# A change to a kernel

A Trainium2 kernel in raw Bass. Each change is traced through the code before it is run; then its result is given, and at the end why.

## The inputs

From the reference program:

~~~python
kernel_name = 'mk_adaln_ffn_d2_seqx_r8_7a10b1'
~~~

The reference program's inputs, by name, type and shape:

~~~text
x: float32 [128, 32, 128]
cond_8: float32 [128, 8]
L0_cond_W_base: float32 [128, 128]
L0_cond_b_base: float32 [128]
L0_cond_As: float32 [8, 16, 128]
L0_cond_Bs: float32 [8, 128, 16]
L0_ffn_weight: float32 [128, 128]
L0_ffn_gamma: float32 [128]
L0_ffn_beta: float32 [128]
L1_cond_skill_gate: float32 [8, 128, 512]
L1_cond_skill_up: float32 [8, 128, 512]
L1_cond_skill_down: float32 [8, 512, 128]
L1_cond_shared_gate: float32 [128, 512]
L1_cond_shared_up: float32 [128, 512]
L1_cond_shared_down: float32 [512, 128]
L1_ffn_w_gate: float32 [384, 128]
L1_ffn_w_up: float32 [384, 128]
L1_ffn_w_down: float32 [128, 384]
~~~

## The kernel

This version passes the check below. Parts that the changes do not touch are left out, as marked.

~~~python
from contextlib import ExitStack
import concourse.bass as bass
from concourse import mybir
F32 = mybir.dt.float32
F32R = mybir.dt.float32r
BF16 = mybir.dt.bfloat16
I32 = mybir.dt.int32
I16 = mybir.dt.int16
U16 = mybir.dt.uint16
U32 = mybir.dt.uint32
ALU = mybir.AluOpType
ACT = mybir.ActivationFunctionType
X = mybir.AxisListType.X
XY = mybir.AxisListType.XY
ADD, SUB, MUL = ALU.add, ALU.subtract, ALU.mult
T = 32
E = 8
SL = 8
NT = 39
NM = 36
NSLOT = SL * NT
XR = 4
DW = 136
RM = 12582912.0
J0 = 2
class Waits:
    def __init__(self, e):
        self.e, self.passed = e, {}
    def wait_ge(self, sem, n):
        if n > self.passed.get(sem.name, 0):
            self.e.wait_ge(sem, n)
            self.passed[sem.name] = n
def program(nc, x, cond, Wb, bb, As, Bs, fw, gamma, beta, sg, su, sd, hg, hu, hd, wg, wu, wd, out):
    ctx = ExitStack()
    with ctx:
        base = 16512
        off = [base]
        def at(name, shape, dt, o=None):
            n = 2 if dt in (BF16, I16, U16) else 4
            for d in shape[1:]:
                n *= d
            n = (n + 31) // 32 * 32
            if o is None:
                o = off[0]
                off[0] += n
            assert o + n <= 229344, (name, o + n)
            return nc.alloc_sbuf_tensor_at(name, shape, dt, offset=o)
        def sem(name):
            return ctx.enter_context(nc.semaphore(name))
        ps = ctx.enter_context(nc.psum_tensor("ps", [128, 4096], F32))
        bank = [ps[:, 512 * i:512 * i + 512] for i in range(8)]
        X1 = at("X1", [128, T, 128], F32)
        WT = at("WT", [128, 2, 2, 512], F32R, base)
        identF = at("identF", [128, 128], F32)
        WQ = at("WQ", [128, 9, 128], F32)
        S = at("S", [128, 192], F32)
# ... lines 57 to 61 left out
        WD = at("WD", [128, 2, E * 512], F32R)
        Wr = at("Wr", [128, 3, 2, 2, 512], F32R)
        RX = off[0]
        XT = at("XT", [128, 2, T, 128], F32R)
        C = at("C", [128, T * DW], F32)
        RH = off[0]
# ... lines 68 to 71 left out
        RQ = off[0]
# ... lines 73 to 75 left out
        RS = off[0]
        SHh = [at(f"SHh{m}", [128, 512], F32R) for m in range(2)]
        SHl = [at(f"SHl{m}", [128, 512], F32R) for m in range(2)]
        SD = at("SD", [128, 2, 512], F32R)
# ... lines 80 to 86 left out
        xTh = at("xTh", [128, 3, 512], F32R)
        xTl = at("xTl", [128, 3, 512], F32R)
        hs = at("hs", [128, 2, 512], F32)
# ... lines 90 to 112 left out
        ST = at("ST", [128, 2, 8], F32)
        KC = at("KC", [128, 8], F32)
        assert off[0] <= RH
        off[0] = RH
        wst = at("wst", [128, 4, 2, 512], F32R)
        WbTh = at("WbTh", [128, 128], F32R)
        WbTl = at("WbTl", [128, 128], F32R)
        AsTh = at("AsTh", [128, 128], F32R)
        AsTl = at("AsTl", [128, 128], F32R)
        BT = at("BT", [128, 128], F32)
# ... lines 123 to 126 left out
        xnT = at("xnT", [128, T * 128], F32, RQ)
# ... lines 128 to 131 left out
        U = at("U", [128, 3, 4096], F32, R1 + 49152)
        G = at("G", [128, 3, 4096], F32, RH)
        tS = at("tS", [128, 4, 1024], F32, R1)
        U_i = at("U_i", [128, 3, 4096], I16, R1)
        UA = at("UA", [128, 12, 1024], I16, R1 + 16384)
# ... lines 137 to 140 left out
        xscr = nc.dram_tensor("xscr", (128, T * 128), F32, kind="Internal").ap()
        wscr = nc.dram_tensor("wscr", (E * 128, 2048), F32, kind="Internal").ap()
        s_cond, s_as, s_wb, s_bs = sem("s_cond"), sem("s_as"), sem("s_wb"), sem("s_bs")
        s_x = [sem(f"s_x{i}") for i in range(5)]
        s_rows, s_fw, s_wq = sem("s_rows"), sem("s_fw"), sem("s_wq")
        s_stg = [sem(f"s_stg{i}") for i in range(8)]
        s_wst = [sem(f"s_wst{i}") for i in range(4)]
        s_wr = [sem(f"s_wr{i}") for i in range(3)]
        s_wz = [sem(f"s_wz{i}") for i in range(NT - NM)]
        s_xs = [sem(f"s_xs{i}") for i in range(2)]
        s_xr, s_ob = sem("s_xr"), sem("s_ob")
        k_const, d_const = sem("k_const"), sem("d_const")
        p_xt, p_wt, p_rows, p_hid, p_z, p_var, p_rst, p_route, p_w2 = (
            sem(n) for n in ("p_xt", "p_wt", "p_rows", "p_hid", "p_z", "p_var", "p_rst", "p_route", "p_w2"))
        a_exp, a_xh, a_wt, a_rows, a_sq, a_zg, a_beta, a_whi = (
            sem(n) for n in ("a_exp", "a_xh", "a_wt", "a_rows", "a_sq", "a_zg", "a_beta", "a_whi"))
        d_xl, d_wt, d_rows, d_hid, d_var, d_xn, d_mx1 = (
            sem(n) for n in ("d_xl", "d_wt", "d_rows", "d_hid", "d_var", "d_xn", "d_mx1"))
        d_rt, d_w2, d_hot, d_absw, d_place, d_parts, d_tern, d_ord, d_et = (
            sem(n) for n in ("d_rt", "d_w2", "d_hot", "d_absw", "d_place", "d_parts", "d_tern", "d_ord", "d_et"))
        k_tab, d_tab, p_tab = sem("k_tab"), sem("d_tab"), sem("p_tab")
        k_wlo, k_rst = sem("k_wlo"), sem("k_rst")
# ... lines 163 to 181 left out
        QSC, XSC, XIV, XPQ = 1, 2, 3, 4
        GSC, GIV, GIX, GPQ, GPR, USC, UIV, UIX = range(5, 13)
        YSC, YIV, YIX, OUS, OUR, OSC, ORC, OIX = range(13, 21)
        RMC, ONE = S4[:, 36:37], S4[0:1, 40:41]
        A0, A1, AZ, AV, AR = (bank[0], bank[1]), bank[2], bank[3], bank[4], (bank[5], bank[7])
        BG, BU, BY, BX = (bank[0], bank[1]), (bank[2], bank[3]), (bank[4], bank[5]), (bank[6], bank[7])
        NG, NR, HK = 2 * E, 2 * E + 3, 4 * J0
        IOTA, PART, TRI0, IDENT, TRI, CTR, HALVES, MEAN, PLACES = 3, 4, 5, 6, 7, 8, 9, 10, 11
        SPLITS = (0, 2, 2, 3, 3, 2, 2, 2, 0, 3, 0, 0)
        LARGEST = {10: 0, 12: 1, 14: 2, 18: 3, 22: 4, 26: 5, 30: 6, 33: 7}
        WDS = {8: (0,), 10: (1, 2), 11: (3, 4)}
        WTURN = (20, 22, 24)
        WHY = "made from the slots' rows alone"
        def on_pool(m):
            return m < 4 or (HK <= m <= 29 and m % 2 == 0)
        def low_at(m):
            return (k_shl if on_pool(m) else d_shl), sum(on_pool(x) == on_pool(m) for x in range(m + 1))
        def cols(j):
            return slice(512 * j, 512 * j + 512)
        def both(A, b=0):
            return A[:, 2 * b:2 * b + 2, :].rearrange("p u n -> p (u n)")
        def wide_c(A):
            return A.rearrange("p (t b) -> p t b", t=4)
        def group(j):
            return C[:, 4 * DW * j:4 * DW * (j + 1)].rearrange("p (t b) -> p t b", t=4)[:, :, 0:128]
        def spot(r):
            return C[:, bass.ds(r, T, step=DW)]
        def place(n):
            return (n if n < HK else n + 2) % 4
        def half(q, h):
            return slice(256 * (q % 2) + 128 * h, 256 * (q % 2) + 128 * h + 128)
        def pair(i):
            return i % 2 if i < NM else 1
        def x_half(a, j):
            return XT[:, a, 4 * j:4 * j + 4, :].rearrange("p t b -> p (t b)")
        SX, IX, SU, IU, SG_, IG, SGQ, S2, I2, S3, I3, SXQ, SGR, TMP, MXC, MXG, MXU, MX2, MX3, RC = range(44, 64)
        GM, UM, G2M, OM = 66, 78, 90, 104
        def col(k):
            return S[:, k:k + 1]
        def slot(s):
            return ps[:, 1024 * s:1024 * s + 1024]
        def sloti(s):
            return slot(s).bitcast(I32)
        def pc(p):
            return slice(1024 * p, 1024 * p + 1024)
        HALF = {"": slice(0, 1024), "a": slice(0, 512), "b": slice(512, 1024)}
        ORDER = [(q, jp) for jp in range(4) for q in range(3)]
        PIECE = [4 * q + jp for q, jp in ORDER]
        POOLED = (3, 6, 9)
# ... lines 231 to 233 left out
        PE_ORDER = "u0 u1 gt u2 gsp u3 u4 u5 u6 u7 u8 u9 u10 u11 ut usp".split()
        ACT_ORDER = ("e0 e1 e2 q0 e3 s0 e4 q1 e5 s1 q2 e6 s2 e7 s3 e8 q4 e9 s4 e10 q5 e11 s5 q7 s6 q8 s7 q10 s8 A4 s9 A7 "
                     "s10 q11 A2 s11a A10 s11b A5 A1 A9 A8 A3 A6 A0 Q0 Q1 Q2 Q3 Q4 Q5 Q6 Q7 Q8 Q9 Q10 A11 Q11").split()
        DVE_ORDER = ("gtop gsc r2 r1 r3 r0 y0 m0 r5 r4 y1 r6 m1 y2 r8 r7 r9 y4 r10 r11 um y5 utop m2 usc m4 y7 m3 m5 y8 m7 "
                     "m6 m8 y10 m10 y11b y11a m9 m11a m11b").split()
        POOL_ORDER = "q6 t0 q3 t1 t2 q9 t3 t4 y3 t5 t6 t7 y6 t8 t9 t10 y9 t11a t11b v0 v1 v2 v3 v4 v5 v6 v7 v8 v9 v10 v11".split()
        OF = {0: 2, 1: 3, 2: 2, 4: 3, 5: 2, 7: 1, 8: 3, 10: 2, 11: 0}
        def nth(order, step):
            return sum(k[0] == step[0] and k[1:2].isdigit() for k in order[:order.index(step) + 1])
        def pooled_nth(step):
            return sum(k[0] == step[0] and int(k[1:]) in POOLED for k in POOL_ORDER[:POOL_ORDER.index(step) + 1] if k[1:].isdigit())
        def part(j, a_, b_):
            return ps[:, 1536 * (j % 2):1536 * (j % 2) + 1536].bitcast(I32).rearrange("p (q n) -> p q n", q=3)[:, :, 128 * a_:128 * b_]
        PARTS = [(0, 1, 2, 3, 4), (0, 2, 4)] + 6 * [(0, 4)]
        OPARTS = [sum(len(x) - 1 for x in PARTS[:j + 1]) for j in range(8)]
        def o_part(j, t):
            return (OPARTS[j - 1] if j else 0) + sum(x <= t for x in PARTS[j][:-1])
        def home(j, t):
            return bank[0 if (j, t // 2) == (7, 1) else 6 + j % 2]
        block = ctx.enter_context(nc.Block())
        @block.tensor
        def _(e):
            w = Waits(e)
            def turn(o_, i_):
                return e.transpose(o_, i_, identF[:, :])
            def mm(o_, l, r, start=True, stop=True):
                return e.matmul(o_, l, r, start=start, stop=stop, skip_group_check=True)
            def busy(k, B, w_, x_):
                for _ in range(k):
                    mm(B, w_, x_)
            def turn_max(k, B, src):
                w.wait_ge(d_col, k + 1)
                turn(B[0:1, 0:128], src).then_inc(p_max, 1)
            def spread_max(k, B):
                w.wait_ge(d_top, k + 1)
                mm(B[:, 128:129], ONE.broadcast_to([1, 128]), S4[0:1, 41 + k:42 + k]).then_inc(p_max, 1)
            w.wait_ge(d_w2, 1)
            w.wait_ge(k_const, IDENT)
            turn(bank[6][:, 384:512], w2r[:, :]).then_inc(p_w2, 1)
            def hidden(i):
                b = i % 3
                w.wait_ge(a_xh, i + 1)
                w.wait_ge(d_wt, 1)
                if i >= 1:
                    w.wait_ge(d_hid, i)
                mm(A1, AsTh[:, :], xTh[:, b, :], True, False)
                mm(A1, AsTl[:, :], xTh[:, b, :], False, False)
                w.wait_ge(d_xl, i + 1)
                mm(A1, AsTh[:, :], xTl[:, b, :], False, True).then_inc(p_hid, 1)
            for n in range(12):
                i = n
                if i < 8:
                    w.wait_ge(s_x[0 if i == 0 else (i + 2) // 2], 16)
                    if i >= 2:
                        w.wait_ge(d_xl, i - 1)
                    for t in range(4):
                        last = turn(A0[i % 2][:, 128 * t:128 * t + 128], X1[:, 4 * i + t, :])
                    last.then_inc(p_xt, 1)
                if n == 0:
                    w.wait_ge(s_as, 16)
                    turn(bank[7][:, 128:256], asr[:, :]).then_inc(p_wt, 1)
                if n == 1:
                    w.wait_ge(s_wb, 16)
                    w.wait_ge(k_const, CTR)
                    mm(bank[5][:, 0:128], wbr[:, :], ctr[:, :]).then_inc(p_wt, 1)
                if n == 2:
# ... lines 300 to 302 left out
                    for k in range(3):
                        last = mm(AZ[:, k:k + 1], grow[0:1, k, :], ONE)
                    last.then_inc(p_rows, 1)
                    w.wait_ge(s_bs, 16)
                    mm(AV[:, 0:128], bsr[:, :], ctr[:, :]).then_inc(p_rows, 1)
                    w.wait_ge(d_rows, 2)
                    mm(AZ[:, 8:9], ctr[:, :], S[:, 143:144]).then_inc(p_rows, 1)
                i = n - 2
                if 0 <= i < 8:
                    b = i % 3
                    w.wait_ge(a_wt, 2)
                    w.wait_ge(a_rows, 2)
                    if i >= 1:
                        w.wait_ge(a_zg, i)
                    mm(AZ, WbTh[:, :], xTh[:, b, :], True, False)
                    w.wait_ge(d_wt, 2)
                    mm(AZ, WbTl[:, :], xTh[:, b, :], False, False)
                    mm(AZ, WbTh[:, :], xTl[:, b, :], False, False)
                    w.wait_ge(d_hid, i + 1)
                    mm(AZ, BT[:, :], hs[:, i % 2, :], False, True).then_inc(p_z, 1)
                if n == 1:
                    w.wait_ge(d_hot, 1)
                    w.wait_ge(k_const, TRI)
                    mm(bank[6][:, 0:8], tri[:, :], S[:, 64:72])
                    mm(bank[6][:, 8:16], ones[:, :], S[:, 64:72]).then_inc(p_route, 1)
                if n == 4:
                    w.wait_ge(d_absw, 1)
                    mm(bank[6][:, 16:17], ones[:, :], S[:, 10:11]).then_inc(p_route, 1)
                if n == 6:
                    w.wait_ge(d_place, 2)
                    mm(bank[6][0:1, 0:NSLOT], bcF[:, :], Pm[:, :]).then_inc(p_route, 1)
                if n == 8:
                    w.wait_ge(d_parts, 2)
                    w.wait_ge(d_ord, 1)
                    mm(bank[6][:, 18:20], ones[:, :], S[:, 46:48])
                    turn(bank[6][:, 384:512], tpos[:, :]).then_inc(p_route, 1)
                if n != 2 and 0 <= n - 1 < 8:
                    hidden(n - 1)
                i = n - 2
                if 0 <= i < 8:
                    w.wait_ge(a_sq, i + 1)
# ... lines 344 to 346 left out
                    for t in range(4):
                        last = mm(AV[:, t:t + 1], sq[:, i % 2, 128 * t:128 * t + 128], KC[:, 4:5])
                    last.then_inc(p_var, 1)
                i = n - 3
                if 0 <= i < 8:
                    w.wait_ge(k_rst, i + 1)
                    w.wait_ge(d_rows, 3)
                    if i >= 2:
                        w.wait_ge(d_xn, i - 1)
                    for t in range(4):
                        last = mm(AR[i % 2][:, 128 * t:128 * t + 128], ST[:, i % 2, 4 + t:5 + t].broadcast_to([128, 128]), identF[:, :])
                    last.then_inc(p_rst, 1)
            w.wait_ge(a_zg, 8)
            busy(12, bank[2], WbTh[:, :], xTh[:, 0, :])
            turn_max(0, bank[6], S[:, 180:181])
# ... lines 362 to 364 left out
            def shared_up(n):
                j, q, b = n // 4, n % 4, n % 2
                ws = slice(128 * q, 128 * q + 128)
                w.wait_ge(d_xt, j + 1)
                w.wait_ge(k_wlo, NR)
                if n >= 2:
                    w.wait_ge(a_sg, n - 1)
# ... lines 372 to 374 left out
                mm(BG[b], SHl[0][:, ws], x_half(0, j), False, False)
                mm(BG[b], SHh[0][:, ws], x_half(1, j), False, True).then_inc(p_sg, 1)
                if n >= 2:
                    w.wait_ge(d_sh, n - 1)
# ... lines 379 to 381 left out
            def shared_down(m):
                j, q = m // 4, m % 4
                k = 0 if j < J0 else j % 2
                ws = slice(128 * q, 128 * q + 128)
                w.wait_ge(*low_at(m))
                if q == 0 and j == 1:
                    w.wait_ge(a_sy, 1)
                if q == 0 and j >= 4:
                    w.wait_ge(d_sy, j - 3)
                mm(BY[k], SD[:, 0, ws], Hh[:, m % 4, :], q == 0, False)
                mm(BY[k], SD[:, 1, ws], Hh[:, m % 4, :], False, False)
                mm(BY[k], SD[:, 0, ws], Hl[:, m % 4, :], False, q == 3).then_inc(p_sd, 1)
# ... lines 394 to 436 left out
            def down(i):
                b = pair(i)
                w.wait_ge(a_wt2, i + 1)
                Z = BY[b][:, 0:256]
# ... lines 441 to 503 left out
            def products(m, k, s):
                q, jp = ORDER[k]
                wh, wl = WFh[:, 3 * m + q, :], WFl[:, 3 * m + q, :]
                for h in range(2):
                    j, B = 2 * jp + h, bank[2 * s + h]
                    w.wait_ge(*((k_xch, j) if j else (a_xch, 1)))
                    mm(B, wh, XCh[:, cols(j)], True, False)
                    mm(B, wl, XCh[:, cols(j)], False, False)
                    w.wait_ge(*((k_xcl, j // 2) if j in (3, 5, 7) else (d_xcl, (1, 2, 3, 0, 4, 0, 5)[j])))
                    last = mm(B, wh, XCl[:, cols(j)], False, True)
                return last
# ... lines 515 to 557 left out
        def _(e):
            w = Waits(e)
            def cp(o_, i_):
                return e.tensor_copy(o_, i_)
            def tt(o_, a, b, op):
                return e.tensor_tensor(o_, a, b, op)
            def ts(o_, a, s1, s2, op0, op1=ALU.bypass):
                return e.tensor_scalar(o_, a, s1, s2, op0, op1)
            def stt(o_, a, s, b, op0, op1):
                return e.scalar_tensor_tensor(out=o_, in0=a, scalar=s, in1=b, op0=op0, op1=op1)
            def red(o_, i_, op, absv=False):
                return e.tensor_reduce(o_, i_, X, op, apply_absolute_value=absv)
            def low(o_, a, hi):
                return tt(o_, a, hi.bitcast(F32), SUB)
            def top(k, B):
                w.wait_ge(p_max, 2 * k + 1)
                red(S4[0:1, 41 + k:42 + k], B[0:1, 0:128], ALU.max).then_inc(d_top, 1)
            routed = 0
            def step(ins):
                nonlocal routed
                ins.then_inc(d_rt, 1)
                routed += 1
                return routed
# ... lines 581 to 595 left out
            n_max = step(e.max(S[:, 24:32], S[:, 16:24]))
            def narrow(i):
                b = i % 3
                w.wait_ge(a_xh, i + 1)
                if i >= 3:
                    w.wait_ge(p_z, i - 2)
                low(xTl[:, b, :], A0[i % 2], xTh[:, b, :]).then_inc(d_xl, 1)
            def hidden(i):
                w.wait_ge(p_hid, i + 1)
                w.wait_ge(d_w2, 2)
                if i >= 2:
                    w.wait_ge(p_z, i - 1)
                tt(hs[:, i % 2, :].rearrange("p (t b) -> p t b", t=4), A1.rearrange("p (t b) -> p t b", t=4),
                   w2T[:, :].rearrange("p (a b) -> p a b", a=1).broadcast_to([128, 4, 128]), MUL).then_inc(d_hid, 1)
            for n in range(12):
                if n < 8:
                    narrow(n)
                if n == 0:
                    w.wait_ge(a_wt, 1)
                    low(AsTl[:, :], bank[7][:, 128:256], AsTh[:, :]).then_inc(d_wt, 1)
                    w.wait_ge(d_rt, n_max)
                    n_i = step(e.max_index(sidx[:, :], S[:, 24:32], S[:, 16:24]))
# ... lines 618 to 637 left out
                if n == 2:
                    hidden(1)
                    w.wait_ge(p_rows, 1)
                    cp(S[:, 8:10], AZ[:, 0:2]).then_inc(d_rows, 1)
                    cp(S[:, 143:144], AZ[:, 2:3]).then_inc(d_rows, 1)
                    w.wait_ge(a_rows, 2)
                    w.wait_ge(d_rows, 1)
                    tt(KC[:, 6:7], KC[:, 5:6], S[:, 8:9], MUL).then_inc(d_rows, 1)
                    w.wait_ge(p_route, 1)
                    step(cp(S[:, 72:80], bank[6][:, 0:8]))
                    n_ = step(ts(S[:, 80:88], bank[6][:, 8:16], 1.0 / SL, 0.5 - 0.5 / SL, MUL, ADD))
                    w.wait_ge(s_fw, 16)
                    red(S[:, 10:11], fwr[:, :], ADD, True).then_inc(d_absw, 1)
                    w.wait_ge(d_rt, n_)
                    n_ = step(ts(S[:, 80:88], S[:, 80:88], RM, RM, ADD, SUB))
                    w.wait_ge(d_rt, n_)
                    n_ = step(cp(S[:, 88:96], S[:, 80:88]))
                    for i in (1, 2):
                        w.wait_ge(d_rt, n_)
                        n_ = step(tt(S[:, 88 + i:89 + i], S[:, 87 + i:88 + i], S[:, 88 + i:89 + i], ADD))
                if n == 3:
                    w.wait_ge(d_rt, n_)
                    n_ = step(tt(S[:, 95:96], S[:, 94:95], S[:, 95:96], ADD))
                    w.wait_ge(d_rt, n_)
                    n_off = step(tt(S[:, 96:104], S[:, 88:96], S[:, 80:88], SUB))
                    step(cp(etF[0:1, NT:NT + 1], S[0:1, 95:96]))
                    n_et = step(ts(etF[:, 0:NT], iof[0:1, 0:NT], S[0:1, 88:89], None, ALU.is_ge))
                    hidden(2)
                    w.wait_ge(d_rt, n_off)
                    n_off = step(stt(S[:, 96:104], S[:, 96:104], float(SL), S[:, 72:80], MUL, ADD))
                def tile_of(i):
                    nonlocal n_et
                    w.wait_ge(d_rt, n_et)
                    n_et = step(stt(etF[:, 0:NT], iof[0:1, 0:NT], S[0:1, 88 + i:89 + i], etF[:, 0:NT], ALU.is_ge, ADD))
                if n == 4:
                    tile_of(1)
                    w.wait_ge(d_rt, n_off)
                    n_off = step(tt(S[:, 48:56], S[:, 48:56], S[:, 96:104], MUL))
                    hidden(3)
                if n in (5, 6, 7, 8):
                    if n == 5:
                        w.wait_ge(k_const, PART)
                        cp(bcF[:, :], bcI[:, :]).then_inc(d_place, 1)
                        w.wait_ge(d_rt, n_tmp)
                        stt(Pm[:, :], iof[:, :], S[:, 43:44], tmpP[:, :], ALU.is_equal, ADD).then_inc(d_place, 1)
                        w.wait_ge(p_route, 2)
                        n_ = step(ts(S[:, 44:45], bank[6][:, 16:17], 0.7 / 16384, None, MUL))
                    if n == 6:
                        w.wait_ge(d_rt, n_)
                        n_7 = step(tt(tsc[:, :], tpos[:, :], tneg[:, :], ADD))
                        step(tt(tpos[:, :], tpos[:, :], tneg[:, :], SUB))
                        w.wait_ge(d_rt, n_7)
                        red(S[:, 46:47], tsc[:, :], ADD).then_inc(d_parts, 1)
                    if n == 7:
                        w.wait_ge(p_route, 3)
                        cp(ordI[:, :], bank[6][0:1, 0:NSLOT]).then_inc(d_ord, 1)
                    hidden(n - 1)
                if n == 9:
                    w.wait_ge(p_route, 4)
                    n_ = step(ts(S[:, 140:141], bank[6][:, 18:19], 1.0, None, ALU.max))
                    cp(tern[:, :], bank[6][:, 384:512]).then_inc(d_tern, 1)
                    w.wait_ge(d_rt, n_)
                    n_ = step(e.reciprocal(S[:, 141:142], S[:, 140:141]))
                i = n - 4
                if 0 <= i < 8:
                    w.wait_ge(a_beta, i + 1)
                    red(S[:, 184 + i:185 + i], xnT[:, cols(i)], ALU.max, True).then_inc(d_mx1, 1)
                if n == 4:
                    tile_of(2)
                    w.wait_ge(d_rt, n_off)
# ... lines 708 to 760 left out
            def shared_hidden(n):
                w.wait_ge(p_su, n + 1)
                w.wait_ge(a_sg, n + 1)
                if 4 <= n < HK:
                    w.wait_ge(*low_at(n - 4))
                if n >= HK + 4:
                    w.wait_ge(*low_at(n - 4))
                tt(HbS[:, place(n), :], Gb[:, n % 2, :], BU[n % 2], MUL).then_inc(d_sh, 1)
            def shared_low(m):
                w.wait_ge(a_shh, m + 1)
                low(Hl[:, m % 4, :], HbS[:, place(m), :], Hh[:, m % 4, :]).then_inc(d_shl, 1)
            for j in range(13):
# ... lines 773 to 792 left out
                n = j - 4
                if 0 <= n < HK:
                    if n == 0:
                        for k in range(4):
                            w.wait_ge(s_wst[k], 64)
                    shared_hidden(n)
                if 1 <= n <= HK and not on_pool(n - 1):
                    shared_low(n - 1)
            w.wait_ge(d_et, 1)
            tiles = e.value_load(etI[0:1, 0, NT:NT + 1], min_val=0, max_val=NT * 512)
            def hidden_of(i):
                w.wait_ge(p_eu, i + 1)
                if i:
                    w.wait_ge(d_ehl, i)
                w.wait_ge(a_eg, i + 1)
                tt(both(HbS), both(Gb), ps[:, 1024:2048], MUL).then_inc(d_eh, 1)
            def low_of(i):
                w.wait_ge(a_ehh, i + 1)
                low(both(Hl, pair(i)), both(HbS), both(Hh, pair(i))).then_inc(d_ehl, 1)
# ... lines 812 to 826 left out
            def wide(c):
                return c.rearrange("p (q a) -> p q a", a=1).broadcast_to([128, 36, 32])
# ... lines 829 to 893 left out
            def c_low(j):
                if j not in (3, 5, 7):
                    w.wait_ge(*((k_xch, j) if j else (a_xch, 1)))
                    low(XCl[:, cols(j)], C_i[:, cols(j)], XCh[:, cols(j)]).then_inc(d_xcl, 1)
            def largest(k, D, m, there):
                p = PIECE[k]
                w.wait_ge(there, k + 1)
                return red(S[:, m + p:m + p + 1], D[:, pc(p)], ALU.max, True)
            def scale(sc, iv, mx, k):
                w.wait_ge(d_sc, XPQ)
                ts(col(sc), mx, col(SXQ), 1e-12, MUL, ALU.max).then_inc(d_sc, 1)
                w.wait_ge(d_sc, k)
                e.reciprocal(col(iv), col(sc)).then_inc(d_sc, 1)
                w.wait_ge(d_sc, k + 1)
                tt(col(iv), col(iv), col(SX), MUL).then_inc(d_sc, 1)
# ... lines 909 to 1000 left out
        def _(e):
            w = Waits(e)
            def do(o_, i_, func=ACT.Copy, **kw):
                return e.activation(o_, i_, func, **kw)
# ... lines 1005 to 1013 left out
            def down_high(k):
                w.wait_ge(s_stg[k], 64 if k < 3 else 48)
                do(WD[:, 0, cols(k)], wdr[:, k, :]).then_inc(a_wdh, 1)
            for n in range(12):
                if n < 8:
                    w.wait_ge(p_xt, n + 1)
                    if n >= 3:
                        w.wait_ge(p_z, n - 2)
                    do(xTh[:, n % 3, :], A0[n % 2]).then_inc(a_xh, 1)
                if n == 0:
                    w.wait_ge(p_wt, 1)
                    do(AsTh[:, :], bank[7][:, 128:256]).then_inc(a_wt, 1)
                if n == 1:
                    w.wait_ge(p_wt, 2)
                    do(WbTh[:, :], bank[5][:, 0:128]).then_inc(a_wt, 1)
                i = n - 4
                if 0 <= i < 8:
                    w.wait_ge(d_xn, i + 1)
                    do(xnT[:, cols(i)], xnT[:, cols(i)], ACT.Identity, bias=S[:, 9:10]).then_inc(a_beta, 1)
                if n == 2:
                    w.wait_ge(p_rows, 2)
                    do(BT[:, :], AV[:, 0:128]).then_inc(a_rows, 1)
                    w.wait_ge(p_rows, 3)
                    do(KC[:, 5:6], AZ[:, 8:9]).then_inc(a_rows, 1)
                i = n - 2
                if 0 <= i < 8:
                    w.wait_ge(p_z, i + 1)
                    if i >= 2:
                        w.wait_ge(p_var, i - 1)
                    do(sq[:, i % 2, :], AZ, ACT.Square, bias=KC[:, 5:6]).then_inc(a_sq, 1)
                    w.wait_ge(d_rows, 3)
                    do(xnT[:, cols(i)], AZ, ACT.Identity, scale=S[:, 8:9], bias=KC[:, 6:7]).then_inc(a_zg, 1)
                for _ in range(SPLITS[n]):
                    b = split % 8
                    w.wait_ge(s_stg[b], 16 * (split // 8 + 1))
                    if 4 <= split < NG:
                        w.wait_ge(s_wst[split % 4], 16 * (split // 4))
                    hi = wst[:, split % 4, 0, :] if split < NG else SHh[split - NG][:, :] if split < NR - 1 else SD[:, 0, :]
                    do(hi, stg[:, b, :]).then_inc(a_whi, 1)
                    split += 1
                for k in WDS.get(n, ()):
                    down_high(k)
            do(S[:, 11:12], S[:, 13:14], ACT.Gelu_apprx_tanh)
            def shared_gelu(n):
                w.wait_ge(p_sg, n + 1)
                if n >= 2:
                    w.wait_ge(d_sh, n - 1)
                do(Gb[:, n % 2, :], BG[n % 2], ACT.Gelu_apprx_tanh).then_inc(a_sg, 1)
            def shared_high(m):
                w.wait_ge(d_sh, m + 1)
                if 4 <= m < HK or m >= HK + 4:
                    w.wait_ge(p_sd, m - 3)
                do(Hh[:, m % 4, :], HbS[:, place(m), :]).then_inc(a_shh, 1)
            def shared_sum(m):
                w.wait_ge(p_sd, m + 1)
                w.wait_ge(k_zero, 1)
                do(group(m // 4), wide_c(BY[0])).then_inc(a_sy, 1)
            for j in range(14):
                if j < 8:
                    w.wait_ge(d_sc, QSC)
                    do(xnT[:, cols(j)], xnT[:, cols(j)], ACT.Identity, scale=S[:, 183:184], bias=RMC).then_inc(a_q, 1)
                if 3 <= j < 11:
                    i = j - 3
                    w.wait_ge(p_x1t, i + 1)
                    w.wait_ge(k_wlo, NR)
                    do(x_half(0, i), bank[5 + i % 3]).then_inc(a_xt, 1)
                    if i < 3:
                        down_high(5 + i)
                n = j - 4
                if n == 0:
                    for k in range(4):
                        w.wait_ge(s_wst[k], 64)
                if 0 <= n < HK:
                    shared_gelu(n)
                if 1 <= n <= HK:
# ... lines 1089 to 1093 left out
            def gelu_of(i):
                w.wait_ge(p_eg, i + 1)
                w.wait_ge(*((d_eh, i) if i else (d_sh, HK)))
                do(both(Gb), ps[:, 0:1024], ACT.Gelu_apprx_tanh).then_inc(a_eg, 1)
            def high_of(i):
                w.wait_ge(d_eh, i + 1)
                w.wait_ge(*((p_ed, i - 1) if i >= 2 else (p_sd, 2 * i + 6)))
                do(both(Hh, pair(i)), both(HbS)).then_inc(a_ehh, 1)
            def down_weights(i):
                at_ = nc.values_load_multi_w_load_instructions(
                    etI[0:1, 0, i:i + 1], engines=(mybir.EngineType.Activation,), min_val=0, max_val=7 * 512,
                    skip_runtime_bounds_check_because=WHY)[1][0]
                if i < 2:
                    w.wait_ge(p_x1t, 4 * i + 4)
                    w.wait_ge(s_xs[i], 64)
                    w.wait_ge(a_wdh, E)
                    w.wait_ge(k_wdl, E)
                else:
                    w.wait_ge(p_ed, i - 1)
                do(WT[:, i % 2, :, :], WD[:, :, bass.ds(at_, 512)]).then_inc(a_wt2, 1)
# ... lines 1114 to 1146 left out
            def c_round(j):
                if j % 2 == 0:
                    w.wait_ge(d_sc, XIV)
                    do(wide_c(C_i[:, cols(j)]), group(j), ACT.Identity, scale=col(IX)).then_inc(a_ci, 1)
                if j == 0:
                    w.wait_ge(a_ci, 1)
                    do(XCh[:, cols(j)], C_i[:, cols(j)]).then_inc(a_xch, 1)
# ... lines 1154 to 1198 left out
        def _(e):
            w = Waits(e)
            def ts(o_, a, s1, s2, op0=MUL, op1=ADD):
                return e.tensor_scalar(o_, a, s1, s2, op0, op1)
            def low(o_, a, hi):
                return e.tensor_tensor(o_, a, hi.bitcast(F32), SUB)
# ... lines 1205 to 1214 left out
            w.wait_ge(k_const, IDENT)
            ts(ctr[:, :], identF[:, :], 1.0, -1.0 / 128).then_inc(k_const, 1)
            e.memset(KC[:, 0:4], -0.5).then_inc(k_const, 1)
            e.memset(KC[:, 4:5], 1.0 / 128).then_inc(k_const, 1)
            e.iota(vint[:, :], pattern=[[0, NT + 1], [1, SL]], base=128, channel_multiplier=0).then_inc(k_const, 1)
            split = 0
            for n in range(12):
                i = n - 2
                if 0 <= i < 8:
                    w.wait_ge(d_var, i + 1)
                    w.wait_ge(k_const, HALVES)
                    if i >= 2:
                        w.wait_ge(p_rst, i - 1)
                    e.tensor_tensor(ST[:, i % 2, 4:8], ST[:, i % 2, 0:4], KC[:, 0:4], ALU.pow).then_inc(k_rst, 1)
                for _ in range(SPLITS[n]):
                    hi, lo = ((wst[:, split % 4, 0, :], wst[:, split % 4, 1, :]) if split < NG else
                              (SHh[split - NG][:, :], SHl[split - NG][:, :]) if split < NR - 1 else (SD[:, 0, :], SD[:, 1, :]))
                    w.wait_ge(a_whi, split + 1)
                    low(lo, stg[:, split % 8, :], hi).then_inc(k_wlo, 1)
                    split += 1
            w.wait_ge(k_const, PLACES)
# ... lines 1236 to 1241 left out
            def down_low(k):
                w.wait_ge(a_wdh, k + 1)
                low(WD[:, 1, cols(k)], wdr[:, k, :], WD[:, 0, cols(k)]).then_inc(k_wdl, 1)
            for k in range(5):
                down_low(k)
# ... lines 1247 to 1249 left out
            def shared_low(m):
                w.wait_ge(a_shh, m + 1)
                low(Hl[:, m % 4, :], HbS[:, place(m), :], Hh[:, m % 4, :]).then_inc(k_shl, 1)
# ... lines 1253 to 1286 left out
            def c_low(j):
                if j % 2:
                    w.wait_ge(d_sc, XIV)
                    ts(wide_c(C_i[:, cols(j)]), group(j), col(IX), 0.0).then_inc(k_ci, 1)
                if j:
                    w.wait_ge(*((k_ci, j // 2 + 1) if j % 2 else (a_ci, j // 2 + 1)))
                    ts(XCh[:, cols(j)], C_i[:, cols(j)], 1.0, 0.0).then_inc(k_xch, 1)
                if j in (3, 5, 7):
                    ts(group(j), wide_c(C_i[:, cols(j)]), 1.0, 0.0).then_inc(k_cf, 1)
                    w.wait_ge(k_xch, j)
                    w.wait_ge(k_cf, j // 2)
                    low(wide_c(XCl[:, cols(j)]), group(j), wide_c(XCh[:, cols(j)])).then_inc(k_xcl, 1)
# ... lines 1299 to 1335 left out
        def _(e):
            w = Waits(e)
            for k, (a_, b_) in enumerate(((0, 4), (4, 8), (8, 16), (16, 24), (24, 32))):
                e.dma_start(X1[:, a_:b_, :], x[:, a_:b_, :]).then_inc(s_x[k], 16)
            for k, v in enumerate((gamma, beta, bb)):
                e.dma_start(grow[0:1, k, :], v.rearrange("(a n) -> a n", a=1)).then_inc(s_rows, 16)
            def staged(n):
                if n < NG:
                    e.dma_start(stg[:, n % 8, :], (sg, su)[n % 2][n // 2]).then_inc(s_stg[n % 8], 16)
                elif n < NR - 1:
                    e.dma_start(stg[:, n % 8, :], (hg, hu)[n - NG]).then_inc(s_stg[n % 8], 16)
                else:
                    e.dma_start(stg[:, n % 8, :].rearrange("p (c h) -> p c h", c=4),
                                hd.rearrange("(c p) h -> p c h", p=128)).then_inc(s_stg[n % 8], 16)
# ... lines 1350 to 1353 left out
            for n in range(NR):
                w.wait_ge(k_wlo, n + 1)
                if n < NG:
                    e.dma_start(wscr[128 * (n // 2):128 * (n // 2) + 128, 1024 * (n % 2):1024 * (n % 2) + 1024],
                                wst[:, n % 4, :, :].bitcast(F32).rearrange("p a h -> p (a h)")).then_inc(s_wst[n % 4], 16)
                if n + 8 < NR:
                    staged(n + 8)
                for k in {11: (0,), 12: (1,), 13: (2,), 14: (3,), 15: (4, 5, 6, 7)}.get(n, ()):
# ... lines 1362 to 1367 left out
            def load_tile(i, done):
                w.wait_ge(d_et, 1)
                row = e.value_load(etI[0:1, 1, i:i + 1], min_val=0, max_val=7 * 128)
                for k in range(4):
                    w.wait_ge(s_wst[k], 64)
                if i in (0, 1):
                    w.wait_ge(k_wdl, E)
                if i >= 3:
                    w.wait_ge(p_eu, i - 2)
                e.dma_start(Wr[:, i % 3, :, :, :].bitcast(F32).rearrange("p m a h -> p (m a h)"),
                            wscr[bass.ds(row, 128), :]).then_inc(done, 16)
            load_tile(2, s_wr[2])
            for j in range(8):
                w.wait_ge(d_x1, j + 1)
                e.dma_start(xscr[:, cols(j)], X1w[:, cols(j)]).then_inc(s_xs[j // 4], 16)
                if j == 3:
                    for i in (0, 1):
# ... lines 1385 to 1404 left out
_INS = ['x', 'cond_8', 'L0_cond_W_base', 'L0_cond_b_base', 'L0_cond_As', 'L0_cond_Bs', 'L0_ffn_weight', 'L0_ffn_gamma',
        'L0_ffn_beta', 'L1_cond_skill_gate', 'L1_cond_skill_up', 'L1_cond_skill_down', 'L1_cond_shared_gate',
        'L1_cond_shared_up', 'L1_cond_shared_down', 'L1_ffn_w_gate', 'L1_ffn_w_up', 'L1_ffn_w_down']
def kernel(**inputs):
# ... lines 1409 to 1414 left out
    for name in _INS:
        a = _np.ascontiguousarray(inputs[name])
        arrays[f"in_{name}_dram"] = a
        args.append(nc.dram_tensor(f"in_{name}_dram", a.shape, _mybir.dt.from_np(a.dtype), kind="ExternalInput").ap())
    args.append(nc.dram_tensor("out_0_dram", (128, 32, 128), _mybir.dt.float32, kind="ExternalOutput").ap())
# ... lines 1420 to 1423 left out
~~~

## The check

Each version is built for the chip and then run in the instruction-level simulator with its race detector on. The run must end, and the outputs must be finite and agree with the reference within bounds. A version can fail by a data race, a semaphore race, a deadlock, NaN or inf, wrong values, a read of memory that it has not written, or a refusal by the build. The simulator fills memory that was never written with NaN and refuses most reads of bytes that still belong to an earlier tile. The race detector takes semaphore waits and drains, with what follows from them, as order. Queue order serves between TensorE's matmuls and transposes, except in the row-tile case below; on another engine it does not order a compute instruction's write after an earlier compute instruction's read, whatever the distance. It also counts as data races, when nothing orders them, two engines on one PSUM bank and 32-partition quadrant, reads included; two matmuls from different row tiles of one tiling mode into one bank and quadrant; and two Pool instructions in which different Q7 cores both read or both write the same 16 partitions, the cores being counted from each operand's start partition. A wait on an engine's compute instruction covers its earlier compute instructions. Most reads of SBUF or PSUM bytes last written under another tensor's name are refused, padding included.

## Change 1, to the kernel above

~~~diff
--- before.py
+++ after.py
@@ -23,6 +23,7 @@
 DW = 136
 RM = 12582912.0
 J0 = 2
+WRING = 5
 class Waits:
     def __init__(self, e):
         self.e, self.passed = e, {}
@@ -114,7 +115,7 @@
         KC = at("KC", [128, 8], F32)
         assert off[0] <= RH
         off[0] = RH
-        wst = at("wst", [128, 4, 2, 512], F32R)
+        wst = at("wst", [128, WRING, 2, 512], F32R)
         WbTh = at("WbTh", [128, 128], F32R)
         WbTl = at("WbTl", [128, 128], F32R)
         AsTh = at("AsTh", [128, 128], F32R)
@@ -144,7 +145,7 @@
         s_x = [sem(f"s_x{i}") for i in range(5)]
         s_rows, s_fw, s_wq = sem("s_rows"), sem("s_fw"), sem("s_wq")
         s_stg = [sem(f"s_stg{i}") for i in range(8)]
-        s_wst = [sem(f"s_wst{i}") for i in range(4)]
+        s_wst = [sem(f"s_wst{i}") for i in range(WRING)]
         s_wr = [sem(f"s_wr{i}") for i in range(3)]
         s_wz = [sem(f"s_wz{i}") for i in range(NT - NM)]
         s_xs = [sem(f"s_xs{i}") for i in range(2)]
@@ -187,11 +188,15 @@
         BG, BU, BY, BX = (bank[0], bank[1]), (bank[2], bank[3]), (bank[4], bank[5]), (bank[6], bank[7])
         NG, NR, HK = 2 * E, 2 * E + 3, 4 * J0
         IOTA, PART, TRI0, IDENT, TRI, CTR, HALVES, MEAN, PLACES = 3, 4, 5, 6, 7, 8, 9, 10, 11
-        SPLITS = (0, 2, 2, 3, 3, 2, 2, 2, 0, 3, 0, 0)
+        SPLITS = (0, 2, 2, 2, 2, 2, 2, 2, 2, 3, 0, 0)
         LARGEST = {10: 0, 12: 1, 14: 2, 18: 3, 22: 4, 26: 5, 30: 6, 33: 7}
         WDS = {8: (0,), 10: (1, 2), 11: (3, 4)}
         WTURN = (20, 22, 24)
         WHY = "made from the slots' rows alone"
+        TURNS = {**{n: (n,) for n in range(2)}, 2: (2, 3), **{n: (n + 1,) for n in range(3, 7)}}
+        BASES = {**{n: (n - 2,) for n in range(2, 8)}, 8: (6, 7)}
+        def stored(k):
+            return 16 * len(range(k, NG, WRING))
         def on_pool(m):
             return m < 4 or (HK <= m <= 29 and m % 2 == 0)
         def low_at(m):
@@ -280,15 +285,36 @@
                 mm(A1, AsTl[:, :], xTh[:, b, :], False, False)
                 w.wait_ge(d_xl, i + 1)
                 mm(A1, AsTh[:, :], xTl[:, b, :], False, True).then_inc(p_hid, 1)
+            def turns(i):
+                w.wait_ge(s_x[0 if i == 0 else (i + 2) // 2], 16)
+                if i >= 2:
+                    w.wait_ge(d_xl, i - 1)
+                for t in range(4):
+                    last = turn(A0[i % 2][:, 128 * t:128 * t + 128], X1[:, 4 * i + t, :])
+                last.then_inc(p_xt, 1)
+            def base_of(i):
+                b = i % 3
+                w.wait_ge(a_wt, 2)
+                w.wait_ge(a_rows, 2)
+                if i >= 1:
+                    w.wait_ge(a_zg, i)
+                mm(AZ, WbTh[:, :], xTh[:, b, :], True, False)
+                w.wait_ge(d_wt, 2)
+                mm(AZ, WbTl[:, :], xTh[:, b, :], False, False)
+                mm(AZ, WbTh[:, :], xTl[:, b, :], False, False)
+                w.wait_ge(d_hid, i + 1)
+                mm(AZ, BT[:, :], hs[:, i % 2, :], False, True).then_inc(p_z, 1)
+            def spread_of(i):
+                w.wait_ge(k_rst, i + 1)
+                w.wait_ge(d_rows, 3)
+                if i >= 2:
+                    w.wait_ge(d_xn, i - 1)
+                for t in range(4):
+                    last = mm(AR[i % 2][:, 128 * t:128 * t + 128], ST[:, i % 2, 4 + t:5 + t].broadcast_to([128, 128]), identF[:, :])
+                last.then_inc(p_rst, 1)
             for n in range(12):
-                i = n
-                if i < 8:
-                    w.wait_ge(s_x[0 if i == 0 else (i + 2) // 2], 16)
-                    if i >= 2:
-                        w.wait_ge(d_xl, i - 1)
-                    for t in range(4):
-                        last = turn(A0[i % 2][:, 128 * t:128 * t + 128], X1[:, 4 * i + t, :])
-                    last.then_inc(p_xt, 1)
+                if n in TURNS:
+                    turns(TURNS[n][0])
                 if n == 0:
                     w.wait_ge(s_as, 16)
                     turn(bank[7][:, 128:256], asr[:, :]).then_inc(p_wt, 1)
@@ -305,21 +331,16 @@
                     last.then_inc(p_rows, 1)
                     w.wait_ge(s_bs, 16)
                     mm(AV[:, 0:128], bsr[:, :], ctr[:, :]).then_inc(p_rows, 1)
+                    hidden(2)
                     w.wait_ge(d_rows, 2)
                     mm(AZ[:, 8:9], ctr[:, :], S[:, 143:144]).then_inc(p_rows, 1)
-                i = n - 2
-                if 0 <= i < 8:
-                    b = i % 3
-                    w.wait_ge(a_wt, 2)
-                    w.wait_ge(a_rows, 2)
-                    if i >= 1:
-                        w.wait_ge(a_zg, i)
-                    mm(AZ, WbTh[:, :], xTh[:, b, :], True, False)
-                    w.wait_ge(d_wt, 2)
-                    mm(AZ, WbTl[:, :], xTh[:, b, :], False, False)
-                    mm(AZ, WbTh[:, :], xTl[:, b, :], False, False)
-                    w.wait_ge(d_hid, i + 1)
-                    mm(AZ, BT[:, :], hs[:, i % 2, :], False, True).then_inc(p_z, 1)
+                if n in BASES:
+                    base_of(BASES[n][0])
+                if n == 2:
+                    turns(3)
+                if n == 8:
+                    spread_of(5)
+                    base_of(7)
                 if n == 1:
                     w.wait_ge(d_hot, 1)
                     w.wait_ge(k_const, TRI)
@@ -336,8 +357,10 @@
                     w.wait_ge(d_ord, 1)
                     mm(bank[6][:, 18:20], ones[:, :], S[:, 46:48])
                     turn(bank[6][:, 384:512], tpos[:, :]).then_inc(p_route, 1)
-                if n != 2 and 0 <= n - 1 < 8:
-                    hidden(n - 1)
+                if n == 1:
+                    hidden(0)
+                if 3 <= n < 8:
+                    hidden(n)
                 i = n - 2
                 if 0 <= i < 8:
                     w.wait_ge(a_sq, i + 1)
@@ -347,15 +370,8 @@
                     for t in range(4):
                         last = mm(AV[:, t:t + 1], sq[:, i % 2, 128 * t:128 * t + 128], KC[:, 4:5])
                     last.then_inc(p_var, 1)
-                i = n - 3
-                if 0 <= i < 8:
-                    w.wait_ge(k_rst, i + 1)
-                    w.wait_ge(d_rows, 3)
-                    if i >= 2:
-                        w.wait_ge(d_xn, i - 1)
-                    for t in range(4):
-                        last = mm(AR[i % 2][:, 128 * t:128 * t + 128], ST[:, i % 2, 4 + t:5 + t].broadcast_to([128, 128]), identF[:, :])
-                    last.then_inc(p_rst, 1)
+                if 0 <= n - 3 < 8 and n != 8:
+                    spread_of(n - 3)
             w.wait_ge(a_zg, 8)
             busy(12, bank[2], WbTh[:, :], xTh[:, 0, :])
             turn_max(0, bank[6], S[:, 180:181])
@@ -608,7 +624,7 @@
                 tt(hs[:, i % 2, :].rearrange("p (t b) -> p t b", t=4), A1.rearrange("p (t b) -> p t b", t=4),
                    w2T[:, :].rearrange("p (a b) -> p a b", a=1).broadcast_to([128, 4, 128]), MUL).then_inc(d_hid, 1)
             for n in range(12):
-                if n < 8:
+                if n < 3:
                     narrow(n)
                 if n == 0:
                     w.wait_ge(a_wt, 1)
@@ -655,6 +671,15 @@
                     for i in (1, 2):
                         w.wait_ge(d_rt, n_)
                         n_ = step(tt(S[:, 88 + i:89 + i], S[:, 87 + i:88 + i], S[:, 88 + i:89 + i], ADD))
+                    hidden(2)
+                i = n - 4
+                if 0 <= i < 8:
+                    w.wait_ge(a_beta, i + 1)
+                    red(S[:, 184 + i:185 + i], xnT[:, cols(i)], ALU.max, True).then_inc(d_mx1, 1)
+                if 2 <= n < 7:
+                    narrow(n + 1)
+                if 3 <= n < 8:
+                    hidden(n)
                 if n == 3:
                     w.wait_ge(d_rt, n_)
                     n_ = step(tt(S[:, 95:96], S[:, 94:95], S[:, 95:96], ADD))
@@ -662,7 +687,6 @@
                     n_off = step(tt(S[:, 96:104], S[:, 88:96], S[:, 80:88], SUB))
                     step(cp(etF[0:1, NT:NT + 1], S[0:1, 95:96]))
                     n_et = step(ts(etF[:, 0:NT], iof[0:1, 0:NT], S[0:1, 88:89], None, ALU.is_ge))
-                    hidden(2)
                     w.wait_ge(d_rt, n_off)
                     n_off = step(stt(S[:, 96:104], S[:, 96:104], float(SL), S[:, 72:80], MUL, ADD))
                 def tile_of(i):
@@ -673,7 +697,6 @@
                     tile_of(1)
                     w.wait_ge(d_rt, n_off)
                     n_off = step(tt(S[:, 48:56], S[:, 48:56], S[:, 96:104], MUL))
-                    hidden(3)
                 if n in (5, 6, 7, 8):
                     if n == 5:
                         w.wait_ge(k_const, PART)
@@ -691,17 +714,12 @@
                     if n == 7:
                         w.wait_ge(p_route, 3)
                         cp(ordI[:, :], bank[6][0:1, 0:NSLOT]).then_inc(d_ord, 1)
-                    hidden(n - 1)
                 if n == 9:
                     w.wait_ge(p_route, 4)
                     n_ = step(ts(S[:, 140:141], bank[6][:, 18:19], 1.0, None, ALU.max))
                     cp(tern[:, :], bank[6][:, 384:512]).then_inc(d_tern, 1)
                     w.wait_ge(d_rt, n_)
                     n_ = step(e.reciprocal(S[:, 141:142], S[:, 140:141]))
-                i = n - 4
-                if 0 <= i < 8:
-                    w.wait_ge(a_beta, i + 1)
-                    red(S[:, 184 + i:185 + i], xnT[:, cols(i)], ALU.max, True).then_inc(d_mx1, 1)
                 if n == 4:
                     tile_of(2)
                     w.wait_ge(d_rt, n_off)
@@ -793,8 +811,8 @@
                 n = j - 4
                 if 0 <= n < HK:
                     if n == 0:
-                        for k in range(4):
-                            w.wait_ge(s_wst[k], 64)
+                        for k in range(WRING):
+                            w.wait_ge(s_wst[k], stored(k))
                     shared_hidden(n)
                 if 1 <= n <= HK and not on_pool(n - 1):
                     shared_low(n - 1)
@@ -1014,12 +1032,14 @@
             def down_high(k):
                 w.wait_ge(s_stg[k], 64 if k < 3 else 48)
                 do(WD[:, 0, cols(k)], wdr[:, k, :]).then_inc(a_wdh, 1)
+            def turned(i):
+                w.wait_ge(p_xt, i + 1)
+                if i >= 3:
+                    w.wait_ge(p_z, i - 2)
+                do(xTh[:, i % 3, :], A0[i % 2]).then_inc(a_xh, 1)
             for n in range(12):
-                if n < 8:
-                    w.wait_ge(p_xt, n + 1)
-                    if n >= 3:
-                        w.wait_ge(p_z, n - 2)
-                    do(xTh[:, n % 3, :], A0[n % 2]).then_inc(a_xh, 1)
+                if n in TURNS and n < 3:
+                    turned(n)
                 if n == 0:
                     w.wait_ge(p_wt, 1)
                     do(AsTh[:, :], bank[7][:, 128:256]).then_inc(a_wt, 1)
@@ -1035,20 +1055,21 @@
                     do(BT[:, :], AV[:, 0:128]).then_inc(a_rows, 1)
                     w.wait_ge(p_rows, 3)
                     do(KC[:, 5:6], AZ[:, 8:9]).then_inc(a_rows, 1)
-                i = n - 2
-                if 0 <= i < 8:
+                for i in BASES.get(n, ()):
                     w.wait_ge(p_z, i + 1)
                     if i >= 2:
                         w.wait_ge(p_var, i - 1)
                     do(sq[:, i % 2, :], AZ, ACT.Square, bias=KC[:, 5:6]).then_inc(a_sq, 1)
+                    if 2 <= n < 7:
+                        turned(n + 1)
                     w.wait_ge(d_rows, 3)
                     do(xnT[:, cols(i)], AZ, ACT.Identity, scale=S[:, 8:9], bias=KC[:, 6:7]).then_inc(a_zg, 1)
                 for _ in range(SPLITS[n]):
                     b = split % 8
                     w.wait_ge(s_stg[b], 16 * (split // 8 + 1))
-                    if 4 <= split < NG:
-                        w.wait_ge(s_wst[split % 4], 16 * (split // 4))
-                    hi = wst[:, split % 4, 0, :] if split < NG else SHh[split - NG][:, :] if split < NR - 1 else SD[:, 0, :]
+                    if WRING <= split < NG:
+                        w.wait_ge(s_wst[split % WRING], 16 * (split // WRING))
+                    hi = wst[:, split % WRING, 0, :] if split < NG else SHh[split - NG][:, :] if split < NR - 1 else SD[:, 0, :]
                     do(hi, stg[:, b, :]).then_inc(a_whi, 1)
                     split += 1
                 for k in WDS.get(n, ()):
@@ -1081,8 +1102,8 @@
                         down_high(5 + i)
                 n = j - 4
                 if n == 0:
-                    for k in range(4):
-                        w.wait_ge(s_wst[k], 64)
+                    for k in range(WRING):
+                        w.wait_ge(s_wst[k], stored(k))
                 if 0 <= n < HK:
                     shared_gelu(n)
                 if 1 <= n <= HK:
@@ -1227,7 +1248,7 @@
                         w.wait_ge(p_rst, i - 1)
                     e.tensor_tensor(ST[:, i % 2, 4:8], ST[:, i % 2, 0:4], KC[:, 0:4], ALU.pow).then_inc(k_rst, 1)
                 for _ in range(SPLITS[n]):
-                    hi, lo = ((wst[:, split % 4, 0, :], wst[:, split % 4, 1, :]) if split < NG else
+                    hi, lo = ((wst[:, split % WRING, 0, :], wst[:, split % WRING, 1, :]) if split < NG else
                               (SHh[split - NG][:, :], SHl[split - NG][:, :]) if split < NR - 1 else (SD[:, 0, :], SD[:, 1, :]))
                     w.wait_ge(a_whi, split + 1)
                     low(lo, stg[:, split % 8, :], hi).then_inc(k_wlo, 1)
@@ -1355,7 +1376,7 @@
                 w.wait_ge(k_wlo, n + 1)
                 if n < NG:
                     e.dma_start(wscr[128 * (n // 2):128 * (n // 2) + 128, 1024 * (n % 2):1024 * (n % 2) + 1024],
-                                wst[:, n % 4, :, :].bitcast(F32).rearrange("p a h -> p (a h)")).then_inc(s_wst[n % 4], 16)
+                                wst[:, n % WRING, :, :].bitcast(F32).rearrange("p a h -> p (a h)")).then_inc(s_wst[n % WRING], 16)
                 if n + 8 < NR:
                     staged(n + 8)
                 for k in {11: (0,), 12: (1,), 13: (2,), 14: (3,), 15: (4, 5, 6, 7)}.get(n, ()):
@@ -1368,8 +1389,8 @@
             def load_tile(i, done):
                 w.wait_ge(d_et, 1)
                 row = e.value_load(etI[0:1, 1, i:i + 1], min_val=0, max_val=7 * 128)
-                for k in range(4):
-                    w.wait_ge(s_wst[k], 64)
+                for k in range(WRING):
+                    w.wait_ge(s_wst[k], stored(k))
                 if i in (0, 1):
                     w.wait_ge(k_wdl, E)
                 if i >= 3:
~~~

### Trace

1. Hunks in diff order.
 - `WRING = 5`, with `wst` going from 4 to 5 slots of 4096 bytes: 16384 becomes 20480 bytes at RH. `WbTh`…`BT` and whatever follows move up 4096.
 - `s_wst` has five semaphores, and `SPLITS` is re-spread.
 - `TURNS`, `BASES` and `stored` are new.
 - PE: `turns`, `base_of` and `spread_of` become helpers. `hidden(2)` goes into n=2, `hidden(n)` for 3..7 moves one trip earlier, and base 7 moves to n=8 behind `spread_of(5)`. Banks A0=0/1, A1=2, AZ=3, AV=4, AR=5/7, and route bank 6.
 - DVE: `narrow(n+1)` and `hidden(n)` run before the routing work of trip n, and the mx1 reduction moves up.
 - ACT: `turned(n+1)` sits between Square and zg.
 - ACT, Pool, SP, DVE: `% WRING`, and waits on `stored(k)`.

2. Ring counts. `stored(k)` takes range(k,16,5): k=0 gives 0,5,10,15 = 64; k=1..4 give three each = 48. Split 5 waits `s_wst[0]`>=16 (store 0), split 9 waits `s_wst[4]`>=16 (store 4), and split 15 waits `s_wst[0]`>=48 (stores 0,5,10). Store 15 follows split 15, so no mixed count arises. Pool's low half follows `a_whi`, which ACT raises after its wait. Both SPLITS tuples sum to 19. All printed users are converted.

3. Does wst slot 4 clash with a later tenant? Lines 68-71 are left out, so the tenant is unseen. DVE waits `stored(k)` for all five before `shared_hidden(0)`, and ACT waits before `shared_gelu(0)`; Pool's `shared_low` follows `a_shh`. The room up to RQ cannot be formed, since lines 123-126 are left out.

4. PE/DVE/ACT at n=2, a deadlock? PE `hidden(2)` needs a_xh 3 (ACT `turned(2)` at the top of n=2), d_xl 3 (DVE `narrow(2)`) and d_hid 2 (DVE `hidden(1)`). DVE then issues both d_rows copies before waiting a_rows 2. PE passes `d_rows` 2, raises p_rows 3, and ACT writes KC. Base 0 runs, then `turns(3)` (d_xl 2). ACT's Square, then `turned(3)`, needs p_z 1 and p_xt 4, both available. DVE's `hidden(2)` needs p_hid 3 and p_z 1. No cycle.

5. Middle trip n=5. PE: `turns(6)` (d_xl 5, from `narrow(4)` at DVE n=3), base 3 (a_zg 3, d_hid 4 from DVE n=3), `hidden(5)` (a_xh 6 and d_xl 6 from n=4, d_hid 5 from n=4), var 3, spread 2. DVE: mx1(1), `narrow(6)`, `hidden(5)`, then the n==5 routing block. Buffers: xTh/xTl slot i%3 is guarded by p_z i-2, and hs slot i%2 by p_z i-1. These hold.

6. Last trips. n=8: base 6, `spread_of(5)` (k_rst 6 from Pool n=7, d_xn 4), base 7 (a_zg 7 from ACT's first pass through (6, 7), d_hid 8 from DVE n=7). ACT's second pass needs p_var 6, which PE raises at n=7, so `sq` slot 1 is free. Progress holds.

7. Moving `hidden` on DVE also removes an order that d_hid used to carry. Which PE accesses leaned on it? Bank 6 is shared by the route matmuls and DVE reads, so each pair needs checking.
 - p_route 2 (n=4) writes cols 16:17 after d_absw. The DVE copies of cols 0:16 precede d_absw on DVE, and a wait on an engine's compute instruction covers its earlier compute instructions. Ordered.
 - p_route 4 (n=8) waits d_ord 1, which is raised by the read of `bank[6][0:1, 0:NSLOT]` itself. Ordered.
 - p_route 3 (n=6): PE does `w.wait_ge(d_place, 2)` and `mm(bank[6][0:1, 0:NSLOT], bcF[:, :], Pm[:, :])`. DVE at n=5 raises d_place 2 on the `stt(Pm…)`, and only after it does `w.wait_ge(p_route, 2)` and `ts(S[:, 44:45], bank[6][:, 16:17], …)`, which increments d_rt. d_place 2 therefore does not cover that read.

8. What else could order this read before the PE write? In the code before the change, DVE ended n=5 with `hidden(n - 1)` = `hidden(4)`, after the `ts`. PE's base 4 at n=6 waited d_hid 5, which covered it. After the change `hidden(4)` runs at DVE n=4, so d_hid 5 is raised one trip before the `ts`. Even `hidden(5)` at DVE n=5 stands before the routing block.

9. PE waits up to p_route 3, one by one:
 - `turns(7)` at n=6: d_xl 6, `narrow(5)`, DVE n=4.
 - base 4: a_zg 4, from ACT n=5, whose inputs are d_xn 2, p_z 4, p_var 2 and p_xt 7.
 - `hidden(5)` at n=5: d_hid 5, d_xl 6, both DVE n=4.
 - var 3: a_sq 4 from ACT n=5; lines 344-346 are left out.
 - spread 2 at n=5: k_rst 3, from Pool n=4 after d_var 3, and d_xn 1.
 - `hidden(6)`, var 4 and spread 3 all come after the route matmul.

 The DVE lines that raise d_var and d_xn are left out (708-760). Pool and PE both handle var i at n=i+2; if DVE does too, d_var 3 belongs to DVE n=4. Only if DVE raised d_var 3 in the tail of n=5 would spread 2 cover the `ts`.

10. Do the two accesses meet? The write covers row 0, columns 0..311 of bank 6; the read covers 128 partitions of column 16. They share the element at partition 0, column 16, and also bank 6, quadrant 0. The Trainium skill's PSUM page says a TensorE write against a VectorE read of one bank and quadrant collides whatever the address, and the hardware does not arbitrate. The check counts this as a data race whether or not the times meet. In time they can be close: PE is released by d_place 2, the instruction right in front of the read.

11. Remaining places. `turns(3)` on bank 1 waits d_xl 2, after both readers. Spread on banks 5 and 7 comes after base 0, which waited a_wt 2 and d_wt 2. `busy` on bank 2 follows a_zg 8, hence p_z 8 and d_hid 8. No further fault appears.

12. Weighing: the ring and pipeline counts close and no deadlock shows. The unordered pair in step 7 remains, between the read of `bank[6][:, 16:17]` and the p_route 3 matmul, which lost its guard when `hidden` moved ahead of the n==5 block. The only reservation is the unseen place of d_var. The forecast is a data race on PSUM bank 6.

Verdict before the run: it fails with a data race (chance of passing: 17 in 100).

### Result

The version failed with a data race.

~~~text
PsumBankConflict: PSUM bank conflict (core 0): PE WRITE(ps) and the earlier DVE READ(ps) both use PSUM bank 6, partitions 0-31, and nothing orders them: the earlier instruction is DVE instruction #75 and engine PE is only synchronized with DVE instructions through #74.
Prior Instruction I-3144 : DVE TensorScalarPtr wait:S[p_route]>=2 out=[dt.float32@S_53_set+44:[[192, 128], [1, 1]]] in=[dt.float32@ps_set+3088:[[4096, 128], [1, 1]], 0.000042724609375] op0=AluOpType.mult reverse0=False op1=AluOpType.bypass reverse1=False apply_transpose=False is_tensor_scalar_addr=False is_scalar_tensor_tensor=False is_tensor_tensor_scan=False negate_second_output=False  update:S[d_rt]++1
Current Instruction I-295 :  PE Matmult wait:S[d_place]>=2 out=[dt.float32@ps_set+3072:[[4096, 1], [1, 312]]] in=[dt.float32@Pm_95_set:[[312, 128], [1, 312]], dt.float32@bcF_103_set:[[1, 128], [1, 1]]] start_tensor_calc=True stop_tensor_calc=True tile_size=(128, 32) tile_position=(0, 0)  update:S[p_route]++1
~~~

## Why change 1 failed

Another version passed the same check. Against the failing version:

~~~diff
--- before.py
+++ after.py
@@ -701,10 +701,10 @@
                     if n == 5:
                         w.wait_ge(k_const, PART)
                         cp(bcF[:, :], bcI[:, :]).then_inc(d_place, 1)
+                        w.wait_ge(p_route, 2)
+                        n_ = step(ts(S[:, 44:45], bank[6][:, 16:17], 0.7 / 16384, None, MUL))
                         w.wait_ge(d_rt, n_tmp)
                         stt(Pm[:, :], iof[:, :], S[:, 43:44], tmpP[:, :], ALU.is_equal, ADD).then_inc(d_place, 1)
-                        w.wait_ge(p_route, 2)
-                        n_ = step(ts(S[:, 44:45], bank[6][:, 16:17], 0.7 / 16384, None, MUL))
                     if n == 6:
                         w.wait_ge(d_rt, n_)
                         n_7 = step(tt(tsc[:, :], tpos[:, :], tneg[:, :], ADD))
~~~

The fault is one DVE read of bank 6 that lost its order against a later matmul. At n=5 the DVE issues `stt(Pm[:, :], …).then_inc(d_place, 1)`, then `w.wait_ge(p_route, 2)` and `ts(S[:, 44:45], bank[6][:, 16:17], …)`, which raises only d_rt. At n=6 the PE does `w.wait_ge(d_place, 2)` and writes `bank[6][0:1, 0:NSLOT]`. That wait covers the DVE through the `stt`, likely the message's #74; the read is #75. The two share partition 0, column 16.

In the passing kernel `hidden(n - 1)`, that is `hidden(4)`, followed the `ts`, and base 4's `w.wait_ge(d_hid, i + 1)` at n=6 covered it. The change issues `hidden(4)` at n=4, so d_hid 5 no longer does.

The repair puts the p_route wait and the `ts` before the `stt`. Then d_place 2 covers the read: a cure, since the matmul now follows that read's completion.

The deciding rule, no two engines unordered on one bank and quadrant, comes from the check and the message. The Trainium skill's PSUM page states the hazard for hardware: no arbitration, error 1004 and mostly wrong data for the reader. A chip is exposed too, as the `stt` that releases the matmul stands right before the read; not run.

The trace in hindsight. Steps 7 and 8 decided it: d_place 2 stops short of the `ts`, and the d_hid cover moved a trip earlier. Two side remarks are false.
- Step 1: "run before the routing work of trip n" fails at n=2, where `hidden(2)` and `narrow(3)` follow the routing block; step 4 orders `hidden(2)` rightly.
- Step 8: "DVE ended n=5 with `hidden(n - 1)`" is inexact: the mx1 reduction for i=1 came after it. The cover by d_hid 5 stands.

The ring counts, 64 and 48, and the SPLITS sum of 19 recount correctly. Step 9 rested on left-out d_var lines; the message settles that doubt, as the PE was ordered only through #74. Step 3 left the wst slot's tenant unseen; the near version's pass shows no clash in the simulator.

To carry over. When a software-pipelining change moves a producer earlier on its queue, list the reads that stood before its semaphore increment and check that each later writer of their PSUM bank and quadrant is still ordered after them: by a wait on the reads themselves or on a compute instruction that their engine issued after them, by an explicit drain, or by what follows from these.
